# A change to a kernel

A Trainium2 kernel in raw Bass. Each change is traced through the code before it is run; then its result is given, and at the end why.

## The inputs

From the reference program:

~~~python
kernel_name = 'mk_flamingo_gated_d2_seqx_r4_42fb79'
~~~

The reference program's inputs, by name, type and shape:

~~~text
x: float32 [32, 128, 256]
ctx_1024: float32 [32, 128, 256]
fside_BxS2_0: float32 [32, 128]
g_xattn: float32 [2]
g_ffn: float32 [2]
L0_xattn_w_q: float32 [256, 256]
L0_xattn_b_q: float32 [256]
L0_xattn_w_k: float32 [256, 256]
L0_xattn_b_k: float32 [256]
L0_xattn_w_v: float32 [256, 256]
L0_xattn_b_v: float32 [256]
L0_xattn_w_o: float32 [256, 256]
L0_xattn_b_o: float32 [256]
L0_ffn_gamma: float32 [256]
L0_ffn_beta: float32 [256]
L0_ffn_Wg: float32 [8, 256]
L0_ffn_bg: float32 [8]
L0_ffn_W1: float32 [8, 1024, 256]
L0_ffn_b1: float32 [8, 1024]
L0_ffn_W2: float32 [8, 256, 1024]
L0_ffn_b2: float32 [8, 256]
L1_xattn_Wq: float32 [256, 256]
L1_xattn_Wk: float32 [256, 256]
L1_xattn_Wv: float32 [256, 256]
L1_xattn_Wo: float32 [256, 256]
L1_ffn_slot_query: float32 [1, 16, 256]
L1_ffn_d_Wq: float32 [256, 256]
L1_ffn_d_Wk: float32 [256, 256]
L1_ffn_d_Wv: float32 [256, 256]
L1_ffn_d_Wo: float32 [256, 256]
L1_ffn_d_bq: float32 [256]
L1_ffn_d_bk: float32 [256]
L1_ffn_d_bv: float32 [256]
L1_ffn_d_bo: float32 [256]
L1_ffn_c_Wq: float32 [256, 256]
L1_ffn_c_Wk: float32 [256, 256]
L1_ffn_c_Wv: float32 [256, 256]
L1_ffn_c_Wo: float32 [256, 256]
L1_ffn_c_bq: float32 [256]
L1_ffn_c_bk: float32 [256]
L1_ffn_c_bv: float32 [256]
L1_ffn_c_bo: float32 [256]
L1_ffn_e_ln_g: float32 [16, 256]
L1_ffn_e_ln_b: float32 [16, 256]
L1_ffn_e_W1: float32 [16, 256, 1024]
L1_ffn_e_b1: float32 [16, 1024]
L1_ffn_e_Wg: float32 [16, 256, 1024]
L1_ffn_e_bg: float32 [16, 1024]
L1_ffn_e_W2: float32 [16, 1024, 256]
L1_ffn_e_b2: float32 [16, 256]
~~~

## The kernel

This version passes the check below. Parts that the changes do not touch are left out, as marked.

~~~python
import itertools
from contextlib import ExitStack
import numpy as np
import concourse.bass as bass
from concourse import mybir
ALU = mybir.AluOpType
ACT = mybir.ActivationFunctionType
AX = mybir.AxisListType.X
F32 = mybir.dt.float32
I32 = mybir.dt.int32
U32 = mybir.dt.uint32
F32R = mybir.dt.float32r
BF16 = mybir.dt.bfloat16
P = 128
B, D, H = 32, 256, 16
DH = D // H
C = D // P
HC = H // C
G = 4
E0, F0 = 8, 1024
E1, F1, NS = 16, 1024, 16
UNITS = 2 * B + E0 - 1
RING = 2
SETS = 6
EARLY_SETS = 4
EARLY_PAIRS = 6
TOKENS = B * P
ROWS_EACH = TOKENS + P
DUMP = E0 * ROWS_EACH
ARENA = 33776
EPS = 1e-5
QSCALE = 0.25
CONSTS = {"ident": 128, "tri": 128, "mask8": 8, "iota8": 8, "thr": 32, "iotau": UNITS, "first": 8, "dsh": 8,
          "parity": 2, "pick": 4, "part": 2, "mine": 8, "mask16": 16, "lnmul": 2, "lnadd": 2}
WEIGHTS = ["q0", "k0", "v0", "o0", "q1", "k1", "v1", "o1", "dv", "do", "cq", "ck", "cv", "co"]
ROWS = ["bo0", "dbv", "dbo", "cbo"]
COLS = ["bq0", "bk0", "bv0", "dbq", "dbk", "cbq", "cbk", "cbv", "gamma", "beta"]
class Track:
    def __init__(self, sem, steps, items, base=0):
        self.sem, self.steps, self.items, self.base = sem, steps, items, base
    def at(self, item, step):
        if isinstance(item, int):
            item = min(item, self.items - 1)
        return item * len(self.steps) + (self.steps.index(step) + 1 + self.base)
def build(nc, a, out):
    ctx = ExitStack()
    with ctx:
        def sb(name, shape, dt=F32):
            return ctx.enter_context(nc.sbuf_tensor(name, shape, dt))
        def sem(name):
            return ctx.enter_context(nc.semaphore(name))
        def track(name, steps, items=B, base=0):
            return Track(sem(name), steps.split(), items, base)
        x_all = sb("x_all", [P, B + 1, D])
        w_sb = sb("w_sb", [P, len(WEIGHTS), C, D])
        row_sb = sb("row_sb", [P, len(ROWS), D])
        col_sb = sb("col_sb", [P, len(COLS), C])
        const = sb("const", [P, sum(CONSTS.values())])
        wg_sb = sb("wg_sb", [P, C, E0])
        bg_sb = sb("bg_sb", [P, E0])
        gates = sb("gates", [P, 4])
        tg = sb("tg", [P, 4])
        qcol = sb("qcol", [P, 3, C])
        eps_sb = sb("eps_sb", [P, 1])
        mhalf = sb("mhalf", [P, 1])
        ones = sb("ones", [P, P])
        bkm = sb("bkm", [P, C, 2])
        nbeta = sb("nbeta", [P, C])
        bvm = sb("bvm", [P, C, 2])
        pick = sb("pick", [P, 4, P], BF16)
        ident_b = sb("ident_b", [P, P], BF16)
        both_rows = sb("both_rows", [P, P], F32R)
        before_r = sb("before_r", [P, P], F32R)
# ... lines 74 to 78 left out
        top_idx = sb("top_idx", [P, B, 2])
        idx8 = sb("idx8", [P, 8], U32)
        slot_f = sb("slot_f", [P, 2, B])
        slot_i = sb("slot_i", [P, 2, B], I32)
        next_row = sb("next_row", [P, E0])
        wts = sb("wts", [P, 2, B])
# ... lines 85 to 91 stand in the diff
        at = 0
        for n, w in CONSTS.items():
            cv[n] = const[:, at:at + w]
            at += w
        w = {n: w_sb[:, i] for i, n in enumerate(WEIGHTS)}
        row = {n: row_sb[:, i] for i, n in enumerate(ROWS)}
        col = {n: col_sb[:, i] for i, n in enumerate(COLS)}
        place = [0]
        def carve(*shape):
            n = int(np.prod(shape))
            v = arena[:, place[0]:place[0] + n]
            place[0] += n
            if len(shape) > 1:
                names = [f"d{i}" for i in range(len(shape))]
                v = v.rearrange(f"p ({' '.join(names)}) -> p {' '.join(names)}", **dict(zip(names[1:], shape[1:])))
            return v
        def rounded(name, first, *shape):
            return nc.alloc_sbuf_tensor_at(name, [P, *shape], F32R, offset=arena_at + 4 * first)
        ctxT = carve(2, C, P)
        xh = carve(2, D)
# ... lines 112 to 114 left out
        pT = carve(G, 4 * P)
# ... lines 116 to 127 left out
        xn = carve(3, D)
# ... lines 129 to 140 left out
        both = rounded("both_r", place[0], E0)
# ... lines 142 to 148 left out
        ring_raw = carve(RING, 2 * C * F0)
# ... lines 150 to 161 left out
        ex = carve(B, E0)
# ... lines 163 to 175 left out
        fs_raw = carve(B // 8 * P)
        fs_rest = carve(B // 8 * P)
# ... lines 178 to 184 stand in the diff
        uprod = carve(UNITS, E0)
        uexp = carve(UNITS)
# ... lines 187 to 197 left out
        zero = arena[:, place[0]:place[0] + D]
# ... lines 199 to 204 left out
        wset = carve(EARLY_SETS, 4, F1)
# ... lines 206 to 232 left out
        def set_at(n):
            if n % SETS < EARLY_SETS:
                return wset[:, n % SETS]
            at = fifth if n % SETS == EARLY_SETS else sixth
            return arena[:, at:at + 4 * F1].rearrange("p (e f) -> p e f", e=4)
        dead = w_sb[:, 0:8].rearrange("p n c d -> p (n c d)")
        sel = dead[:, 0:4 * P].rearrange("p (t r) -> p t r", t=4)
        prep_w = w_sb[:, 0:2]
        slotT = dead[:, 2 * C * D:2 * C * D + C * NS].rearrange("p (c s) -> p c s", c=C)
        sqT = dead[:, 2 * C * D + C * NS:2 * C * D + 2 * C * NS].rearrange("p (c s) -> p c s", c=C)
        qbd = dead[:, 2 * C * D + 2 * C * NS:2 * C * D + 2 * C * NS + C * P].rearrange("p (c h s) -> p c h s", c=C, h=HC)
# ... lines 244 to 258 left out
        psS = ctx.enter_context(nc.psum_tensor("psS", [P, 2, 512], F32))
        psT = ctx.enter_context(nc.psum_tensor("psT", [P, 2, 512], F32))
        ps = [psS[:, 0, :], psS[:, 1, :], psT[:, 0, :], psT[:, 1, :]]
        ps += [ctx.enter_context(nc.psum_tensor(f"ps{i}", [P, 512], F32)) for i in range(4, 8)]
# ... lines 263 to 269 stand in the diff
        ld_x = [sem("ld_x0"), sem("ld_x1")]
        scat = [sem("scat0"), sem("scat1")]
        def before(eng, s, value):
            if not isinstance(value, int) or value > 0:
                eng.wait_ge(s, value)
        def settled(eng):
            eng.sem_inc(passed, 1)
        def dma_at(i, u, n=1):
            return (i - u) * (8 * n) + 16 * n
        def pipeline(eng, body, first=-2, last=B + 4, steady=(4, B - 2)):
# ... lines 280 to 286 left out
        def valid(i):
            return not isinstance(i, int) or 0 <= i < B
        a0_last, a1_last, m0_last, m1_last = {}, {}, {}, {}
        ld_prep, ld_set, ld_slots = sem("ld_prep"), [sem(f"ld_set{i}") for i in range(SETS)], sem("ld_slots")
        prep_p, prep_v = sem("prep_p"), sem("prep_v")
# ... lines 292 to 294 left out
        ld_ring = [sem(f"ld_ring{i}") for i in range(RING)]
        ld_ring_sw = [sem(f"ld_ring_sw{i}") for i in range(RING)]
        ring_ready, first_hi = sem("ring_ready"), sem("first_hi")
        def queries(pe, i, bank):
            for m in range(C):
                for c in range(C):
                    last = nc.tensor.matmul(ps[bank][:, m * D:(m + 1) * D], w["cq"][:, c, m * P:(m + 1) * P],
                                            x_all[:, 2 * i:2 * i + 2, c * P:(c + 1) * P], start=c == 0, stop=c == C - 1)
            last.then_inc(q_p.sem, 1)
        def queries_out(act, i, bank):
            act.wait_ge(q_p.sem, q_p.at(i, "q"))
            for m in range(C):
                last = nc.scalar.activation(x_all[:, 2 * i:2 * i + 2, m * P:(m + 1) * P],
# ... lines 308 to 313 stand in the diff
            wq, wk, wv, wo = (w[f"{c}{L}"] for c in "qkvo")
            ld_ctx = [sem(n + "ld_ctx0"), sem(n + "ld_ctx1")]
# ... lines 316 to 320 left out
            o_p = track(n + "o_p", "avT aT O")
# ... lines 322 to 325 left out
            ln_v = track(n + "ln_v", "stats mean xh")
# ... lines 327 to 329 left out
            if A:
                rt_p = track(n + "rt_p", "xnT lg")
                rk_p = track(n + "rk_p", "rank")
                rk_v = track(n + "rk_v", "oh both pos run ohp slot put")
                rt_a = track(n + "rt_a", "xnT")
                rt_v = track(n + "rt_v", "lg top idx keep")
                bias_g = track(n + "bias_g", "x")
                n2_v = track(n + "n2_v", "stats mean rv xn grow shift res")
                n2_g = track(n + "n2_g", "rstd")
            else:
# ... lines 340 to 346 left out
                x2_p = track(n + "x2_p", "pT av")
                x2_a = track(n + "x2_a", "pT")
                x2_v = track(n + "x2_v", "rz pn mask sum")
                st_x = [sem(n + "st_x0"), sem(n + "st_x1")]
# ... lines 351 to 373 stand in the diff
                        sp.dma_start(x_dram[k - 4], x_all[:, k - 3]).then_inc(st_x[k % 2], 16)
                    if A and valid(k + 4) and k + 4 >= 2:
                        before(sp, ln_v.sem, ln_v.at(k + 2, "stats"))
                        sp.dma_start(x_all[:, k + 5], a["x"][k + 4]).then_inc(ld_x[k % 2], 16)
                    if valid(k + 3) and k + 3 >= 2:
# ... lines 379 to 384 stand in the diff
            def tensor(pe):
                def scores(k, h):
# ... lines 387 to 419 left out
                    if valid(k - 1):
                        for j in range(4):
                            for b in range(2):
                                p = slice(32 * (2 - 2 * h + b), 32 * (2 - 2 * h + b) + 32)
# ... lines 424 to 449 stand in the diff
                    scores(k, 0)
                    if valid(k - 2):
                        pe.wait_ge(av_a.sem, av_a.at(k - 2, "av"))
                        before(pe, out_v.sem, out_v.at(k - 3, "x"))
                        for g in range(G):
                            last = nc.tensor.transpose(ps[7][:, g * P:(g + 1) * P], avS[:, g, :], cv["ident"])
                        last.then_inc(o_p.sem, 1)
                    if valid(k + 1):
                        pe.wait_ge(ld_ctx[(k + 1) % 2], dma_at(k + 1, (k + 1) % 2))
# ... lines 459 to 469 left out
                    if A and valid(k - 4):
                        pe.wait_ge(rk_v.sem, rk_v.at(k - 4, "both"))
# ... lines 472 to 476 left out
                        pe.wait_ge(n4_v.sem, n4_v.at(k - 4, "xh"))
# ... lines 478 to 482 left out
                        pe.wait_ge(ln_v.sem, ln_v.at(k + 1, "xh"))
# ... lines 484 to 497 left out
                    if A and valid(k - 3):
                        pe.wait_ge(n2_v.sem, n2_v.at(k - 3, "xn"))
                        before(pe, av_a.sem, av_a.at(k - 2, "av"))
                        before(pe, rk_v.sem, rk_v.at(k - 4, "run") if valid(k - 4) else 0)
# ... lines 502 to 513 left out
                    if not A and valid(k - 5):
                        pe.wait_ge(x2_v.sem, x2_v.at(k - 5, "pn"))
                        before(pe, pre_a.sem, pre_a.at(k + 1, "xT"))
                        for c in range(C):
                            last = nc.tensor.transpose(ps[5][:, c * P:(c + 1) * P], pn[:, c, :], cv["ident"])
# ... lines 519 to 524 stand in the diff
                                                        xT[:, c, :], start=c == 0, stop=c == C - 1)
                        last.then_inc(pre_p.sem, 1)
# ... lines 527 to 532 left out
                    if valid(k - 2):
# ... lines 534 to 537 left out
                        last.then_inc(o_p.sem, 1)
                    if not A and valid(k - 4):
                        before(pe, pre_a.sem, pre_a.at(k + 1, "V"))
                        before(pe, x2_a.sem, x2_a.at(k - 5, "pT"))
# ... lines 542 to 546 left out
                        pe.wait_ge(x2_a.sem, x2_a.at(k - 5, "pT"))
# ... lines 548 to 557 left out
                    if valid(k - 1):
# ... lines 559 to 561 left out
                        if A:
                            before(pe, rt_v.sem, rt_v.at(k - 3, "lg"))
                            before(pe, rk_v.sem, rk_v.at(k - 4, "run") if valid(k - 4) else 0)
                        else:
                            before(pe, x1_v.sem, x1_v.at(k - 4, "s1"))
                        for g in range(G):
                            for j in range(4):
                                last = nc.tensor.matmul(ps[4][32 * j:32 * (j + 1), g * P:(g + 1) * P],
# ... lines 570 to 577 stand in the diff
                            act.wait_ge(ld_ring[i], 16)
                        nc.scalar.copy(ring_hi[:, i, o:o + 512], ring_raw[:, i, o:o + 512]).then_inc(first_hi, 1)
                    if valid(k - 2):
                        act.wait_ge(av_p.sem, av_p.at(k - 2, "av"))
                        before(act, o_p.sem, o_p.at(k - 3, "avT"))
# ... lines 583 to 626 left out
                    if not A and valid(k - 5):
                        act.wait_ge(x2_p.sem, x2_p.at(k - 5, "pT"))
# ... lines 629 to 646 left out
            def vector(dve):
# ... lines 648 to 654 stand in the diff
                        dve.wait_ge(fs_v, 1)
                        nc.vector.scalar_tensor_tensor(out=fs_rest, in0=fs_part[:, :], scalar=cv["part"][:, 0:1], in1=fs_raw,
                                                       op0=ALU.mult, op1=ALU.add).then_inc(fs_v, 1)
                        dve.wait_ge(fs_v, 2)
                        nc.vector.tensor_copy(fs_part[:, :], fs_rest).then_inc(fs_v, 1)
# ... lines 660 to 674 stand in the diff
                        nc.vector.bn_stats(stat[:, 1, :], x_all[:, ln_i + 1]).then_inc(n2_v.sem, 1)
                    if A and valid(sl_i):
                        dve.wait_ge(rt_v.sem, rt_v.at(sl_i, "keep"))
                        nc.vector.tensor_tensor(oh2, top_idx[:, sl_i, :, None].to_broadcast([P, 2, E0]),
                                                cv["iota8"][:, None, :].to_broadcast([P, 2, E0]), ALU.is_equal)\
                            .then_inc(rk_v.sem, 1)
                        dve.wait_ge(rk_v.sem, rk_v.at(sl_i, "oh"))
                        before(dve, rk_p.sem, rk_p.at(sl_i - 1, "rank"))
                        nc.vector.tensor_tensor(both[:, :], oh2[:, 0, :], oh2[:, 1, :], ALU.add).then_inc(rk_v.sem, 1)
# ... lines 684 to 690 left out
                    if not A and valid(sl_i):
# ... lines 692 to 694 left out
                        before(dve, x2_p.sem, x2_p.at(sl_i - 1, "pT"))
# ... lines 696 to 746 left out
                        dve.wait_ge(rk_v.sem, rk_v.at(sl_i, "run"))
# ... lines 748 to 826 left out
                    if A and 8 <= k < 24:
                        i, o = (k - 8) // 8, (k - 8) % 8 * 512
                        dve.wait_ge(first_hi, k - 7)
                        last = nc.vector.tensor_tensor(ring_lo[:, i, o:o + 512], ring_raw[:, i, o:o + 512],
# ... lines 831 to 836 stand in the diff
                    pool.wait_ge(t.sem, t.at(i, vname))
# ... lines 838 to 850 left out
                for k in steps:
                    if not A and valid(k + 3) and k >= -1:
                        gather(k + 3)
                    if A and valid(k - 3):
# ... lines 855 to 863 stand in the diff
                        rsqrt(n4_g, 1, k - 3, "var", "rstd")
                    if valid(k + 2):
# ... lines 866 to 877 stand in the diff
                        for c in range(2):
                            nc.gpsimd.indirect_dma_start(
                                out=xs_dram[:, :],
# ... lines 881 to 889 stand in the diff
        dn_p = track("m0_dn_p", "y", UNITS, base=1)
        def routing():
# ... lines 892 to 903 stand in the diff
                def ue(v):
                    return v[:, None, :].to_broadcast([P, UNITS, E0])
# ... lines 906 to 913 stand in the diff
                nc.vector.tensor_reduce(nblk, blk, AX, ALU.add).then_inc(s, 1)
                dve.wait_ge(s, at("n"))
                nc.vector.tensor_tensor_scan(cend, ones[:, 0:E0], nblk, 0.0, ALU.mult, ALU.add).then_inc(s, 1)
                dve.wait_ge(s, at("end"))
# ... lines 918 to 920 left out
                tt(ucmp, cv["iotau"][:, :, None].to_broadcast([P, UNITS, E0]), ue(cend), ALU.is_ge).then_inc(s, 1)
                dve.wait_ge(s, at("cmp"))
                tt(uprod, ucmp, ue(dst), ALU.mult).then_inc(s, 1)
                nc.vector.tensor_reduce(uexp, ucmp, AX, ALU.add).then_inc(s, 1)
                dve.wait_ge(s, at("prod"))
                nc.vector.tensor_reduce(ustart, uprod, AX, ALU.add).then_inc(s, 1)
                dve.wait_ge(s, at("pick"))
# ... lines 928 to 930 left out
                ts(ulow, uexp, float(E0 - 1), None, ALU.min).then_inc(s, 1)
                ts(unit_s[:, :], ufirst[0:1, :], float(DUMP), None, ALU.min).then_inc(s, 1)
                dve.wait_ge(s, at("least"))
                nc.vector.tensor_copy(unit_e[:, :], ulow[0:1, :]).then_inc(s, 1)
                tt(ex, top_val[:, :, :], top_val[:, :, 0, None].to_broadcast([P, B, E0]), ALU.subtract).then_inc(s, 1)
            def scalar(act):
                act.wait_ge(route_v.sem, route_v.at(0, "ex"))
                nc.scalar.activation(ex.rearrange("p b e -> p (b e)"), ex.rearrange("p b e -> p (b e)"), ACT.Exp)\
                    .then_inc(route_a, 1)
# ... lines 940 to 948 left out
            link(nc.vector.scalar_tensor_tensor(out=shift2, in0=shift, scalar=float(P), in1=cv["first"],
                                                op0=ALU.mult, op1=ALU.add))
# ... lines 951 to 964 left out
        def moe0():
# ... lines 966 to 983 left out
            def sync(sp):
                def first_row(j):
                    return sp.value_load(unit_s[0:1, j:j + 1], min_val=0, max_val=DUMP)
                def rows_in(j):
                    sp.dma_start(xs[:, j % 2, :], xs_dram[bass.ds(first_row(j), P), :]).then_inc(ld_xs[j % 2], 16)
# ... lines 989 to 995 stand in the diff
                for j in range(UNITS + 1):
# ... lines 997 to 999 left out
                    if j == UNITS:
                        sp.wait_ge(b1_v.sem, b1_v.at(UNITS - 1, "h1"))
                        for i in range(2):
                            sp.dma_start(ctxT[:, i].rearrange("p c t -> p (c t)"), a["ctxT"][i])\
                                .then_inc(a1_last["ctx"][i], 16)
# ... lines 1005 to 1007 left out
            def gpsimd(pool):
                pool.sem_inc(dn_p.sem, dn_p.base)
                pool.wait_ge(route_v.sem, route_v.at(0, "wait"))
                for e in range(RING, E0):
# ... lines 1012 to 1015 left out
                    pool.dma_start(ring_raw[:, r, :], a["w12"][e]).then_inc(ld_ring_sw[r], 16)
# ... lines 1017 to 1022 left out
            def tensor(pe):
                def expert(j):
                    return nc.values_load_multi_w_load_instructions(unit_e[0:1, j:j + 1], engines=[pe.engine],
                                                                    min_val=0, max_val=E0 - 1)[1][0]
# ... lines 1027 to 1032 left out
                pe.wait_ge(route_v.sem, route_v.at(0, "unit_e"))
# ... lines 1034 to 1078 left out
            def scalar(act):
                for j in range(-1, UNITS + 1):
                    u = j % 2
                    if ok(j - 1):
                        for q, bank in ((0, 3), (1, 4)):
                            act.wait_ge(tp_p.sem, tp_p.at(j - 1, "ab"[q]))
                            before(act, dn_p.sem, dn_p.at(j - 2, "y") if j >= 2 else 0)
                            nc.scalar.copy(hT_hi[:, 4 * q:4 * q + 4, :], ps[bank][:, :]).then_inc(tp_a.sem, 1)
                    if ok(j + 1):
                        act.wait_ge(x_p.sem, x_p.at(j + 1, "x"))
                        before(act, up_p.sem, up_p.at(j - 1, "h1"))
                        for c in range(C):
                            last = nc.scalar.activation(xT_hi[:, 1 - u, c, :], ps[0][:, c * P:(c + 1) * P], ACT.Identity,
                                                        bias=col["beta"][:, c:c + 1], scale=col["gamma"][:, c:c + 1])
                        last.then_inc(x_a.sem, 1)
                        act.wait_ge(x_a.sem, x_a.at(j + 1, "hi"))
                        before(act, x_v.sem, x_v.at(j, "lo"))
                        for c in range(C):
                            last = nc.scalar.activation(xoff[:, c, :], xT_hi[:, 1 - u, c, :], ACT.Identity,
                                                        bias=nbeta[:, c:c + 1])
                        last.then_inc(x_a.sem, 1)
                    if ok(j):
                        for h in range(2):
                            act.wait_ge(b1_v.sem, b1_v.at(j, f"h{h}"))
                            v = hid[:, u, h * 512:(h + 1) * 512]
                            nc.scalar.activation(v, v, ACT.Gelu).then_inc(ge_a.sem, 1)
# ... lines 1105 to 1394 left out
        def combine():
            n = "c_"
            N = B // 2
# ... lines 1398 to 1449 left out
                        before(pe, t_a.sem, t_a.at(i - 2, "pT"))
# ... lines 1451 to 1460 left out
                        pe.wait_ge(t_a.sem, t_a.at(i - 1, "pT"))
# ... lines 1462 to 1469 left out
            def scalar(act):
                def values(q, half):
                    act.wait_ge(v_p.sem, v_p.at(q, "v"))
                    before(act, o_p.sem, o_p.at(2 * q - 3, "o"))
                    for j in (2 * half, 2 * half + 1):
                        nc.scalar.copy(cvo[:, q % 2, j].rearrange("p c d -> p (c d)"), ps[3 + j][:, :]).then_inc(v_a.sem, 1)
                values(0, 0)
                values(0, 1)
                for i in range(N + 1):
                    if ok(i - 1):
                        act.wait_ge(t_p.sem, t_p.at(i - 1, "pT"))
                        before(act, o_p.sem, o_p.at(i - 3, "o"))
                        nc.scalar.copy(cpT[:, (i - 1) % 2].rearrange("p c t -> p (c t)"), ps[2][:, :]).then_inc(t_a.sem, 1)
                    if ok(i):
                        act.wait_ge(s_v.sem, s_v.at(i, "sub"))
                        v = csc[:, i % 2].rearrange("p b d -> p (b d)")
                        nc.scalar.activation(v, v, ACT.Exp).then_inc(e_a.sem, 1)
                    if i % 2 == 1 and i < N - 1:
                        values((i + 1) // 2, 0)
                    if i % 2 == 0 and 2 <= i < N:
                        values(i // 2, 1)
            def vector(dve):
                for i in range(N + 2):
# ... lines 1493 to 1509 left out
                    if ok(i):
# ... lines 1511 to 1517 left out
                        before(dve, t_p.sem, t_p.at(i - 1, "pT"))
                        nc.vector.tensor_tensor(heads(cpn), heads(e), r[:, :, None].to_broadcast([P, 2 * H, NS]), ALU.mult)\
                            .then_inc(p_v.sem, 1)
            def gpsimd(pool):
                pool.wait_ge(m1_last["kv"].sem, m1_last["kv"].at(B // 8 - 1, "k"))
                for i in range(N):
                    before(pool, s_p.sem, s_p.at(i - 2, "s"))
                    for b in range(2):
                        turn = HC - 2 * ((2 * i + b) % 4)
                        last = nc.gpsimd.tensor_tensor(ckb[:, i % 2, b],
                                                       kT[:, :, None, :, 2 * i + b].to_broadcast([P, C, HC, NS]),
                                                       cv["mask16"][:, None, turn:turn + HC, None].to_broadcast([P, C, HC, NS]),
                                                       ALU.mult)
                    last.then_inc(k_g.sem, 1)
# ... lines 1532 to 1551 stand in the diff
                nc.vector.memset(eps_sb[:, :], EPS)
# ... lines 1553 to 1600 stand in the diff
                def chained(n):
                    def program(e):
                        for p in of[n]:
                            p(e)
                    return program
                if of[0]:
                    block.sync(chained(0))
                if of[1]:
                    block.tensor(chained(1))
                if of[2]:
                    block.scalar(chained(2))
                if of[3]:
# ... lines 1613 to 1620 stand in the diff
        return m.reshape(-1, P, m.shape[-1]).transpose(1, 0, 2).reshape(P, -1)
# ... lines 1622 to 1624 left out
    squares = [f["L0_xattn_w_q"], f["L0_xattn_w_k"], f["L0_xattn_w_v"][:, heads], f["L0_xattn_w_o"][heads],
               f["L1_xattn_Wq"].T, f["L1_xattn_Wk"].T, f["L1_xattn_Wv"].T[:, heads], f["L1_xattn_Wo"].T[heads],
               f[p + "d_Wv"], f[p + "d_Wo"], f[p + "c_Wq"], f[p + "c_Wk"], f[p + "c_Wv"], f[p + "c_Wo"]]
    rows = [f["L0_xattn_b_o"], f[p + "d_bv"], f[p + "d_bo"], f[p + "c_bo"]]
    cols = [f["L0_xattn_b_q"], f["L0_xattn_b_k"], f["L0_xattn_b_v"][heads], f[p + "d_bq"], f[p + "d_bk"], f[p + "c_bq"], f[p + "c_bk"], f[p + "c_bv"],
            f["L0_ffn_gamma"], f["L0_ffn_beta"]]
    t = np.arange(P)
    const = np.concatenate([np.eye(P), t[:, None] < t[None, :], t[:, None] // DH == np.arange(HC),
# ... lines 1633 to 1641 left out
    w12 = np.concatenate([
# ... lines 1643 to 1687 left out
~~~

## The check

Each version is built for the chip and then run in the instruction-level simulator with its race detector on. The run must end, and the outputs must be finite and agree with the reference within bounds. A version can fail by a data race, a semaphore race, a deadlock, NaN or inf, wrong values, a read of memory that it has not written, or a refusal by the build. The simulator fills memory that was never written with NaN and refuses most reads of bytes that still belong to an earlier tile. The race detector takes semaphore waits and drains, with what follows from them, as order. Queue order serves between TensorE's matmuls and transposes, except in the row-tile case below; on another engine it does not order a compute instruction's write after an earlier compute instruction's read, whatever the distance. It also counts as data races, when nothing orders them, two engines on one PSUM bank and 32-partition quadrant, reads included; two matmuls from different row tiles of one tiling mode into one bank and quadrant; and two Pool instructions in which different Q7 cores both read or both write the same 16 partitions, the cores being counted from each operand's start partition. A wait on an engine's compute instruction covers its earlier compute instructions. Most reads of SBUF or PSUM bytes last written under another tensor's name are refused, padding included.

## Change 1, to the kernel above

~~~diff
--- before.py
+++ after.py
@@ -85,7 +85,6 @@
         unit_e = sb("unit_e", [1, UNITS], I32)
         unit_s = sb("unit_s", [1, UNITS], I32)
         cend_i = sb("cend_i", [1, E0], I32)
-        next_i = sb("next_i", [1, E0], I32)
         arena_at = nc.sbuf_base
         arena = sb("arena", [P, ARENA])
         cv = {}
@@ -178,7 +177,6 @@
         fs_part = nc.alloc_sbuf_tensor_at("fs_part", [P, B // 8 * P], BF16, offset=arena_at + 4 * place[0])
         place[0] = route_at
         cnt = carve(E0)
-        cnt_w = carve(E0)
         blk = carve(E0, B)
         dst = carve(E0)
         ucmp = carve(UNITS, E0)
@@ -263,7 +261,8 @@
         xs_dram = nc.dram_tensor("xs_rows", (DUMP + P, D), F32, kind="Internal").ap()
         x_dram = nc.dram_tensor("x_end_rows", (B, P, D), F32, kind="Internal").ap()
         ys_dram = nc.dram_tensor("ys_rows", (UNITS * P, D), F32, kind="Internal").ap()
-        ld_const, zeroed, tails = sem("ld_const"), sem("zeroed"), sem("tails")
+        ld_const, zeroed = sem("ld_const"), [sem("zeroed0"), sem("zeroed1")]
+        zero_dump, ld_kv, ld_q, ld_first = sem("zero_dump"), sem("ld_kv"), sem("ld_q"), sem("ld_first")
         ld_w = sem("ld_w")
         passed = sem("passed")
         setup_v, setup_a, setup_p = sem("setup_v"), sem("setup_a"), sem("setup_p")
@@ -308,6 +307,42 @@
                                             ps[bank][:, m * D:(m + 1) * D].rearrange("p (b t) -> p b t", b=2),
                                             ACT.Identity, bias=qcol[:, 2, m:m + 1], scale=QSCALE)
             last.then_inc(q_a.sem, 1)
+        xn_columns = xn.rearrange("p i d -> p (i d)")[:, 0:4 * P].rearrange("p (n t) -> p n t", n=4)
+        def folded(pe):
+            pe.wait_ge(setup_v, 4)
+            pe.wait_ge(ld_const, 16 * 5)
+            for c in range(C):
+                nc.tensor.matmul(ps[7][:, 0:D], xn_columns[:, c, :], w["o0"][:, c, :], start=c == 0, stop=c == C - 1)
+            for c in range(C):
+                last = nc.tensor.matmul(ps[7][:, D:D + E0], xn_columns[:, C + c, :], wg_sb[:, c, :],
+                                        start=c == 0, stop=c == C - 1)
+            last.then_inc(setup_p, 1)
+        def tables(dve):
+            dve.wait_ge(ld_const, 16 * 5)
+            nc.vector.tensor_copy(next_row[:, :], cv["first"])
+            nc.vector.tensor_tensor(bvm[:, :, :], col["cbv"][:, :, None].to_broadcast([P, C, 2]),
+                                    cv["parity"][:, None, :].to_broadcast([P, C, 2]), ALU.mult)
+            nc.vector.tensor_scalar(nbeta[:, :], col["beta"], -1.0, None, ALU.mult)
+            for n, name in ((1, "dbq"), (2, "cbq")):
+                nc.vector.tensor_scalar(qcol[:, n, :], col[name], QSCALE, None, ALU.mult)
+            for c in range(C):
+                nc.vector.tensor_scalar(xn_columns[:, C + c, :], ones[:, :], col["beta"][:, c:c + 1], None, ALU.mult)
+                last = nc.vector.tensor_scalar(xn_columns[:, c, :], ones[:, :], col["bv0"][:, c:c + 1], None, ALU.mult)
+            last.then_inc(setup_v, 1)
+            for j in range(4):
+                nc.vector.tensor_scalar(pick[:, j, :], ones[:, :], cv["pick"][:, j:j + 1], None, ALU.mult)
+            nc.vector.tensor_copy(both_rows[:, :], ones[:, :])
+            nc.vector.tensor_copy(before_r[:, :], cv["tri"])
+        def folded_rows(dve):
+            dve.wait_ge(setup_p, 1)
+            nc.vector.tensor_tensor(row["bo0"], ps[7][:, 0:D], row["bo0"], ALU.add).then_inc(setup_v, 1)
+            nc.vector.tensor_tensor(bg_sb[:, :], ps[7][:, D:D + E0], bg_sb[:, :], ALU.add)
+            for c in range(C):
+                nc.vector.tensor_scalar(wg_sb[:, c, :], wg_sb[:, c, :], col["gamma"][:, c:c + 1], None, ALU.mult)
+            dve.wait_ge(setup_a, 1)
+            nc.vector.tensor_scalar(row["cbo"], row["cbo"], tg[:, 3:4], None, ALU.mult)
+            dve.wait_ge(setup_v, 5)
+            nc.vector.tensor_scalar(row["bo0"], row["bo0"], tg[:, 0:1], None, ALU.mult).then_inc(setup_v, 1)
         def attention(L):
             n = f"a{L}_"
             A = L == 0
@@ -351,23 +386,23 @@
                 end_g = track(n + "end_g", "x")
                 a1_last.update(ctx=ld_ctx, v=x2_v, o=out_v, m=m_a, s=s_p)
             steps = range(-2, B + 4 if A else B + 5)
+            if A:
+                a0_last.update(ctx=ld_ctx)
             def sync(sp):
-                for i in range(2 if A else 0):
-                    sp.dma_start(ctxT[:, i].rearrange("p c t -> p (c t)"), a["ctxT"][i]).then_inc(ld_ctx[i], 16)
                 for k in steps:
                     if A and k == B:
                         sp.wait_ge(pre_p.sem, pre_p.at(B - 1, "Q"))
                         for n_, name in enumerate(("dq", "dkT")):
                             sp.dma_start(prep_w[:, n_].rearrange("p c d -> p (c d)"), a[name]).then_inc(ld_prep, 16)
                         sp.dma_start(slotT, a["slotT"].rearrange("p (c s) -> p c s", c=C)).then_inc(ld_prep, 16)
-                    if A and 0 <= k < RING:
-                        sp.dma_start(ring_raw[:, k, :], a["w12"][k]).then_inc(ld_ring[k], 16)
-                    if A and k == RING:
+                    if A and 4 <= k < 4 + RING:
+                        sp.dma_start(ring_raw[:, k - 4, :], a["w12"][k - 4]).then_inc(ld_ring[k - 4], 16)
+                    if A and k == 8:
                         sp.dma_start(w_sb[:, 4:].rearrange("p n c d -> p (n c d)"), a["weights"][:, 4 * C * D:])\
                             .then_inc(ld_w, 16)
-                    if not A and 0 <= k < EARLY_SETS:
-                        sp.dma_start(set_at(k).rearrange("p e f -> p (e f)"), a["wset"][k]).then_inc(ld_set[k], 16)
-                    if not A and k == EARLY_SETS:
+                    if not A and 3 <= k < 3 + EARLY_SETS:
+                        sp.dma_start(set_at(k - 3).rearrange("p e f -> p (e f)"), a["wset"][k - 3]).then_inc(ld_set[k - 3], 16)
+                    if not A and k == 3 + EARLY_SETS:
                         sp.dma_start(dead[:, 0:12 * P], a["slots"]).then_inc(ld_slots, 16)
                     if not A and valid(k - 4):
                         sp.wait_ge(end_g.sem, end_g.at(k - 4, "x"))
@@ -379,6 +414,10 @@
                         i = k + 3
                         before(sp, pre_p.sem, pre_p.at(k + 1, "V"))
                         sp.dma_start(ctxT[:, i % 2].rearrange("p c t -> p (c t)"), a["ctxT"][i]).then_inc(ld_ctx[i % 2], 16)
+                    if A and valid(k):
+                        before(sp, zeroed[k % 2], dma_at(k - 2, k % 2) if k >= 2 else 0)
+                        sp.dma_start(xs_dram[0:DUMP, :].rearrange("(e r) d -> r e d", e=E0)[k * P:(k + 1) * P],
+                                     zero[:, None, :].to_broadcast([P, E0, D])).then_inc(zeroed[k % 2], 16)
                 if not A:
                     for s in st_x:
                         sp.wait_ge(s, 8 * B)
@@ -424,26 +463,12 @@
                                 last = nc.tensor.matmul(psT[:, b, j * P:(j + 1) * P], pick[p, j, :], mT[p, :],
                                                         start=False, stop=j == 3, skip_group_check=True)
                         last.then_inc(st_p.sem, 1)
+                if A:
+                    pe.wait_ge(ld_first, 32)
+                    pe.wait_ge(ld_kv, 16)
+                else:
+                    pe.wait_ge(ld_w, 16)
                 for k in steps:
-                    if A and k == B + 2:
-                        pe.wait_ge(ld_prep, 48)
-                        for m in range(C):
-                            for c in range(C):
-                                last = nc.tensor.matmul(ps[2][:, m * NS:(m + 1) * NS], prep_w[:, 0, c, m * P:(m + 1) * P],
-                                                        slotT[:, c, :], start=c == 0, stop=c == C - 1)
-                        last.then_inc(prep_p, 1)
-                    if A and k == B + 3:
-                        pe.wait_ge(prep_v, 3)
-                        for c in range(C):
-                            for m in range(C):
-                                last = nc.tensor.matmul(ps[1][:, c * D + m * P:c * D + (m + 1) * P],
-                                                        prep_w[:, 1, m, c * P:(c + 1) * P],
-                                                        qbd[:, m, :, :].rearrange("p h s -> p (h s)"), start=True, stop=True)
-                        last.then_inc(prep_p, 1)
-                        for m in range(C):
-                            last = nc.tensor.matmul(ps[2][:, m:m + 1], qbd[:, m, :, :].rearrange("p h s -> p (h s)"),
-                                                    col["dbk"][:, m:m + 1], start=True, stop=True)
-                        last.then_inc(prep_p, 1)
                     if not A and k == B + 4:
                         pe.wait_ge(m_a.sem, m_a.at(B - 1, "mT"))
                         queries(pe, 0, 6)
@@ -519,6 +544,8 @@
                         last.then_inc(x2_p.sem, 1)
                     if valid(k + 1):
                         pe.wait_ge(pre_a.sem, pre_a.at(k + 1, "xT"))
+                        if A and k == -1:
+                            pe.wait_ge(ld_q, 16)
                         for m in range(C):
                             for c in range(C):
                                 last = nc.tensor.matmul(ps[6][:, m * P:(m + 1) * P], wq[:, c, m * P:(m + 1) * P],
@@ -570,8 +597,34 @@
                                                         vz[:, (k - 1) % 3, 4 * g + j, :, :], pT[:, g, j * P:(j + 1) * P],
                                                         start=True, stop=True)
                         last.then_inc(av_p.sem, 1)
+                    if A and k == 0:
+                        folded(pe)
+                    if A and k == B + 2:
+                        pe.wait_ge(ld_prep, 48)
+                        for m in range(C):
+                            for c in range(C):
+                                last = nc.tensor.matmul(ps[2][:, m * NS:(m + 1) * NS], prep_w[:, 0, c, m * P:(m + 1) * P],
+                                                        slotT[:, c, :], start=c == 0, stop=c == C - 1)
+                        last.then_inc(prep_p, 1)
+                    if A and k == B + 3:
+                        pe.wait_ge(prep_v, 3)
+                        for c in range(C):
+                            for m in range(C):
+                                last = nc.tensor.matmul(ps[1][:, c * D + m * P:c * D + (m + 1) * P],
+                                                        prep_w[:, 1, m, c * P:(c + 1) * P],
+                                                        qbd[:, m, :, :].rearrange("p h s -> p (h s)"), start=True, stop=True)
+                        last.then_inc(prep_p, 1)
+                        for m in range(C):
+                            last = nc.tensor.matmul(ps[2][:, m:m + 1], qbd[:, m, :, :].rearrange("p h s -> p (h s)"),
+                                                    col["dbk"][:, m:m + 1], start=True, stop=True)
+                        last.then_inc(prep_p, 1)
             def scalar(act):
+                if A:
+                    act.wait_ge(setup_v, 3)
                 for k in steps:
+                    if A and k == 1:
+                        act.wait_ge(ld_const, 16 * 5)
+                        nc.scalar.activation(tg[:, :], gates[:, :], ACT.Tanh).then_inc(setup_a, 1)
                     if A and 8 <= k < 24:
                         i, o = (k - 8) // 8, (k - 8) % 8 * 512
                         if o == 0:
@@ -648,7 +701,7 @@
                 if not A:
                     nc.vector.memset(m2[:, :, :, :].rearrange("p g e j -> p (g e j)"), 0.0)
                 for k in steps:
-                    if A and k == 1:
+                    if A and k == 3:
                         dve.wait_ge(ld_fs, 32)
                         nc.vector.tensor_copy(mine[:, :], cv["mine"])
                         nc.vector.tensor_copy(fs_part[:, :], fs_raw).then_inc(fs_v, 1)
@@ -660,15 +713,10 @@
                         dve.wait_ge(fs_v, 3)
                         nc.vector.scalar_tensor_tensor(out=fs3[:, :, :].rearrange("p n t -> p (n t)"), in0=fs_part[:, :],
                                                        scalar=cv["part"][:, 1:2], in1=fs_rest, op0=ALU.mult, op1=ALU.add)
-                    if A and k == B + 2:
-                        dve.wait_ge(prep_p, 1)
-                        for m in range(C):
-                            nc.vector.tensor_scalar(sqT[:, m, :], ps[2][:, m * NS:(m + 1) * NS], QSCALE, qcol[:, 1, m:m + 1],
-                                                    ALU.mult, ALU.add).then_inc(prep_v, 1)
-                        dve.wait_ge(prep_v, 2)
-                        nc.vector.tensor_tensor(qbd, sqT[:, :, None, :].to_broadcast([P, C, HC, NS]),
-                                                cv["mask8"][:, None, :, None].to_broadcast([P, C, HC, NS]), ALU.mult)\
-                            .then_inc(prep_v, 1)
+                    if A and k == 0:
+                        tables(dve)
+                    if A and k == 2:
+                        folded_rows(dve)
                     cur, nxt, out_i, ln_i, rt_i, sl_i = k, k + 2, k - 2, k - 3, k - (3 if A else 4), k - (4 if A else 5)
                     if A and valid(ln_i):
                         dve.wait_ge(out_v.sem, out_v.at(ln_i, "x"))
@@ -831,6 +879,15 @@
                                                        ring_hi[:, i, o:o + 512], ALU.subtract)
                         if o == 7 * 512:
                             last.then_inc(ring_ready, 1)
+                    if A and k == B + 2:
+                        dve.wait_ge(prep_p, 1)
+                        for m in range(C):
+                            nc.vector.tensor_scalar(sqT[:, m, :], ps[2][:, m * NS:(m + 1) * NS], QSCALE, qcol[:, 1, m:m + 1],
+                                                    ALU.mult, ALU.add).then_inc(prep_v, 1)
+                        dve.wait_ge(prep_v, 2)
+                        nc.vector.tensor_tensor(qbd, sqT[:, :, None, :].to_broadcast([P, C, HC, NS]),
+                                                cv["mask8"][:, None, :, None].to_broadcast([P, C, HC, NS]), ALU.mult)\
+                            .then_inc(prep_v, 1)
             def gpsimd(pool):
                 def rsqrt(t, j, i, vname, rname):
                     nc.gpsimd.tensor_tensor(rstd[:, j, 0:1], mv[:, j, 1:2], eps_sb[:, :], ALU.add).then_inc(t.sem, 1)
@@ -855,9 +912,6 @@
                         pool.wait_ge(n2_v.sem, n2_v.at(k - 3, "rv"))
                         before(pool, n2_v.sem, n2_v.at(k - 4, "shift"))
                         nc.gpsimd.tensor_tensor(rq, rv, mhalf[:, :].to_broadcast([P, 2]), ALU.pow).then_inc(n2_g.sem, 1)
-                    if A and valid(k + 1):
-                        pool.wait_ge(ln_v.sem, ln_v.at(k + 1, "xh"))
-                        nc.gpsimd.tensor_tensor(x_all[:, k + 2], x_all[:, k + 2], row["bo0"], ALU.add).then_inc(bias_g.sem, 1)
                     if not A and valid(k - 3):
                         pool.wait_ge(n4_v.sem, n4_v.at(k - 3, "mean"))
                         before(pool, n4_v.sem, n4_v.at(k - 4, "xh"))
@@ -866,12 +920,16 @@
                         pool.wait_ge(ln_v.sem, ln_v.at(k + 2, "mean"))
                         before(pool, ln_v.sem, ln_v.at(k + 1, "xh"))
                         rsqrt(ln_g, 0, k + 2, "var", "rstd")
+                    if A and valid(k - 1):
+                        if k == 1:
+                            pool.wait_ge(setup_v, 6)
+                        pool.wait_ge(ln_v.sem, ln_v.at(k - 1, "xh"))
+                        nc.gpsimd.tensor_tensor(x_all[:, k], x_all[:, k], row["bo0"], ALU.add).then_inc(bias_g.sem, 1)
                     if not A and valid(k - 4):
                         pool.wait_ge(n4_v.sem, n4_v.at(k - 4, "xh"))
                         nc.gpsimd.tensor_tensor(x_all[:, k - 3], x_all[:, k - 3], row["cbo"], ALU.add).then_inc(end_g.sem, 1)
                     if A and valid(k - 4):
-                        if k == 4:
-                            pool.wait_ge(zeroed, 16)
+                        pool.wait_ge(zeroed[k % 2], dma_at(k - 4, k % 2))
                         if valid(k - 1):
                             pool.wait_ge(st_p.sem, st_p.at(k - 1, "b"))
                         pool.wait_ge(rk_v.sem, rk_v.at(k - 4, "put"))
@@ -881,9 +939,9 @@
                                 out_offset=bass.IndirectOffsetOnAxis(ap=idx_put[:, k % 2, c:c + 1].bitcast(U32), axis=0),
                                 in_=xn[:, (k - 4) % 3, :], in_offset=None).then_inc(scat[k % 2], 16)
             if A:
-                a0_last["run"], a0_last["o"] = rk_v, o_p
+                a0_last.update(run=rk_v, o=o_p)
             return sync, tensor, scalar, vector, gpsimd
-        route_v = track("route_v", "first count rows blk n end wait dst cmp prod uexp pick start least unit_s unit_e ex", 1)
+        route_v = track("route_v", "first blk n end wait dst cmp prod uexp pick start least unit_s unit_e ex", 1)
         route_a = sem("route_a")
         slot_v = sem("slot_v")
         ld_b1, ld_b2 = sem("ld_b1"), sem("ld_b2")
@@ -892,12 +950,6 @@
             def sync(sp):
                 sp.wait_ge(a0_last["o"].sem, a0_last["o"].at(B - 1, "O"))
                 sp.dma_start(b1_sb.rearrange("p e f -> p (e f)"), a["b1"].partition_broadcast(P)).then_inc(ld_b1, 16)
-                sp.wait_ge(route_v.sem, route_v.at(0, "rows"))
-                rows = nc.values_load_multi_w_load_instructions(next_i[0:1, 0:E0], engines=[sp.engine],
-                                                                min_val=0, max_val=DUMP)[1]
-                for e in range(E0):
-                    sp.dma_start(xs_dram[bass.ds(rows[e], P), :], zero[:, :])\
-                        .then_inc(tails, 16)
             def vector(dve):
                 tt, ts = nc.vector.tensor_tensor, nc.vector.tensor_scalar
                 s, at = route_v.sem, lambda step: route_v.at(0, step)
@@ -906,8 +958,6 @@
                 dve.wait_ge(a0_last["run"].sem, a0_last["run"].at(B - 1, "run"))
                 tt(cnt, next_row[:, :], cv["first"], ALU.subtract).then_inc(s, 1)
                 dve.wait_ge(s, at("first"))
-                nc.vector.tensor_copy(next_i[:, :], next_row[0:1, :]).then_inc(s, 1)
-                nc.vector.tensor_copy(cnt_w, cnt).then_inc(s, 1)
                 tt(blk, cnt[:, :, None].to_broadcast([P, E0, B]), cv["thr"][:, None, :].to_broadcast([P, E0, B]),
                    ALU.is_gt).then_inc(s, 1)
                 dve.wait_ge(s, at("blk"))
@@ -989,7 +1039,7 @@
                 sp.wait_ge(route_v.sem, route_v.at(0, "unit_e"))
                 for s in scat:
                     sp.wait_ge(s, 16 * B)
-                sp.wait_ge(tails, 16 * E0)
+                sp.wait_ge(zero_dump, 16)
                 rows_in(0)
                 rows_in(1)
                 sp.dma_start(b2_sb.rearrange("p e d -> p (e d)"), a["b2"].partition_broadcast(P)).then_inc(ld_b2, 16)
@@ -1532,20 +1582,26 @@
             return sync, tensor, scalar, vector, gpsimd
         def setup():
             def sync(sp):
+                ctx_in = a0_last["ctx"]
+                squares = a["weights"]
                 sp.dma_start(x_all[:, 1], a["x"][0]).then_inc(ld_x[0], 16)
+                sp.dma_start(w_sb[:, 1:3].rearrange("p n c d -> p (n c d)"), squares[:, C * D:3 * C * D]).then_inc(ld_kv, 16)
+                sp.dma_start(ctxT[:, 0].rearrange("p c t -> p (c t)"), a["ctxT"][0]).then_inc(ctx_in[0], 16)
+                sp.dma_start(const[:, :], a["const"]).then_inc(ld_first, 16)
+                sp.dma_start(col_sb[:, :, :].rearrange("p n c -> p (n c)"), a["cols"]).then_inc(ld_first, 16)
+                sp.dma_start(w_sb[:, 0].rearrange("p c d -> p (c d)"), squares[:, 0:C * D]).then_inc(ld_q, 16)
                 sp.dma_start(x_all[:, 2], a["x"][1]).then_inc(ld_x[1], 16)
-                for dst, src in ((const[:, :], a["const"]),
-                                 (w_sb[:, 0:4].rearrange("p n c d -> p (n c d)"), a["weights"][:, 0:4 * C * D]),
-                                 (col_sb[:, :, :].rearrange("p n c -> p (n c)"), a["cols"]),
+                sp.dma_start(ctxT[:, 1].rearrange("p c t -> p (c t)"), a["ctxT"][1]).then_inc(ctx_in[1], 16)
+                for dst, src in ((w_sb[:, 3].rearrange("p c d -> p (c d)"), squares[:, 3 * C * D:4 * C * D]),
                                  (wg_sb[:, :, :].rearrange("p c e -> p (c e)"), a["wg"]),
-                                 (row_sb[:, :, :].rearrange("p n d -> p (n d)"), a["rows"].partition_broadcast(P)),
+                                 (gates[:, :], a["gates"].partition_broadcast(P)),
                                  (bg_sb[:, :], a["bg"].partition_broadcast(P)),
-                                 (gates[:, :], a["gates"].partition_broadcast(P))):
+                                 (row_sb[:, :, :].rearrange("p n d -> p (n d)"), a["rows"].partition_broadcast(P))):
                     sp.dma_start(dst, src).then_inc(ld_const, 16)
                 sp.dma_start(fs_raw, a["fside"]).then_inc(ld_fs, 16)
                 sp.dma_start(fsT[:, :], a["fsideT"]).then_inc(ld_fs, 16)
                 sp.wait_ge(setup_v, 1)
-                sp.dma_start(xs_dram[DUMP:DUMP + P, :], zero[:, :]).then_inc(zeroed, 16)
+                sp.dma_start(xs_dram[DUMP:DUMP + P, :], zero[:, :]).then_inc(zero_dump, 16)
             def vector(dve):
                 nc.vector.memset(zero[:, :], 0.0).then_inc(setup_v, 1)
                 nc.vector.memset(ones[:, :], 1.0).then_inc(setup_v, 1)
@@ -1553,48 +1609,12 @@
                 nc.vector.memset(mhalf[:, :], -0.5)
                 nc.vector.memset(vz[:, :, :, 1, :], 1.0)
                 nc.vector.memset(m2[:, :, :, :].rearrange("p g e j -> p (g e j)"), 0.0)
-                dve.wait_ge(ld_const, 16 * 7)
-                nc.vector.tensor_copy(next_row[:, :], cv["first"])
+                dve.wait_ge(ld_first, 32)
+                nc.vector.tensor_scalar(qcol[:, 0, :], col["bq0"], QSCALE, None, ALU.mult)
                 nc.vector.tensor_copy(ident_b[:, :], cv["ident"])
                 nc.vector.tensor_tensor(bkm[:, :, :], col["bk0"][:, :, None].to_broadcast([P, C, 2]),
-                                        cv["parity"][:, None, :].to_broadcast([P, C, 2]), ALU.mult)
-                nc.vector.tensor_tensor(bvm[:, :, :], col["cbv"][:, :, None].to_broadcast([P, C, 2]),
-                                        cv["parity"][:, None, :].to_broadcast([P, C, 2]), ALU.mult)
-                nc.vector.tensor_scalar(nbeta[:, :], col["beta"], -1.0, None, ALU.mult)
-                for n, name in enumerate(("bq0", "dbq", "cbq")):
-                    nc.vector.tensor_scalar(qcol[:, n, :], col[name], QSCALE, None, ALU.mult)
-                dve.wait_ge(setup_v, 2)
-                nc.vector.tensor_copy(both_rows[:, :], ones[:, :])
-                for j in range(4):
-                    nc.vector.tensor_scalar(pick[:, j, :], ones[:, :], cv["pick"][:, j:j + 1], None, ALU.mult)
-                nc.vector.tensor_copy(before_r[:, :], cv["tri"])
-                for c in range(C):
-                    nc.vector.tensor_scalar(pT[:, C + c, 0:P], ones[:, :], col["beta"][:, c:c + 1], None, ALU.mult)
-                    last = nc.vector.tensor_scalar(pT[:, c, 0:P], ones[:, :], col["bv0"][:, c:c + 1], None, ALU.mult)
-                last.then_inc(setup_v, 1)
-                dve.wait_ge(setup_p, 1)
-                nc.vector.tensor_tensor(row["bo0"], ps[0][:, 0:D], row["bo0"], ALU.add).then_inc(setup_v, 1)
-                dve.wait_ge(setup_p, 2)
-                nc.vector.tensor_tensor(bg_sb[:, :], ps[1][:, 0:E0], bg_sb[:, :], ALU.add)
-                for c in range(C):
-                    nc.vector.tensor_scalar(wg_sb[:, c, :], wg_sb[:, c, :], col["gamma"][:, c:c + 1], None, ALU.mult)
-                dve.wait_ge(setup_v, 4)
-                dve.wait_ge(setup_a, 1)
-                nc.vector.tensor_scalar(row["bo0"], row["bo0"], tg[:, 0:1], None, ALU.mult)
-                nc.vector.tensor_scalar(row["cbo"], row["cbo"], tg[:, 3:4], None, ALU.mult)
-            def tensor(pe):
-                pe.wait_ge(setup_v, 3)
-                pe.wait_ge(ld_const, 16 * 7)
-                for c in range(C):
-                    last = nc.tensor.matmul(ps[0][:, 0:D], pT[:, c, 0:P], w["o0"][:, c, :], start=c == 0, stop=c == C - 1)
-                last.then_inc(setup_p, 1)
-                for c in range(C):
-                    last = nc.tensor.matmul(ps[1][:, 0:E0], pT[:, C + c, 0:P], wg_sb[:, c, :], start=c == 0, stop=c == C - 1)
-                last.then_inc(setup_p, 1)
-            def scalar(act):
-                act.wait_ge(ld_const, 16 * 7)
-                nc.scalar.activation(tg[:, :], gates[:, :], ACT.Tanh).then_inc(setup_a, 1)
-            return sync, tensor, scalar, vector, None
+                                        cv["parity"][:, None, :].to_broadcast([P, C, 2]), ALU.mult).then_inc(setup_v, 1)
+            return sync, None, None, vector, None
         def run(*stages):
             with nc.Block() as block:
                 of = [[s[n] for s in stages if s[n]] for n in range(5)]
@@ -1613,8 +1633,8 @@
                     block.vector(chained(3))
                 if of[4]:
                     block.gpsimd(chained(4))
-        run(setup())
-        run(attention(0), routing(), moe0(), attention(1), moe1(), combine())
+        stages = attention(0), routing(), moe0(), attention(1), moe1(), combine()
+        run(setup(), *stages)
 def arrange(i):
     f = {k: np.ascontiguousarray(v) for k, v in i.items()}
     def chunks(m):
~~~

### Trace

1. Hunks in order.
- `next_i`, `cnt_w` go; later arena carves move down 8 floats.
- `zeroed` becomes two semaphores; `zero_dump, ld_kv, ld_q, ld_first` are new; `tails` goes.
- `folded`, `tables`, `folded_rows` appear, using `xn_columns`, `ps[7]`, `setup_v`, `setup_p`.
- Sync: `ctxT` loads move to setup; ring, `ld_w` and `ld_set` loads come later; each `k` zeroes 128 rows per expert of `xs_dram`.
- Tensor: entry waits; prep matmuls move to iteration end; `ld_q` wait at k = -1; `folded` at k = 0.
- Scalar: `setup_v` 3 at entry; tanh at k = 1.
- Vector: side features to k = 3, `tables` at 0, `folded_rows` at 2, prep to iteration end.
- Pool: bias add moves from item k+1 to k-1; scatter waits `zeroed[k % 2]`.
- Routing loses the rows and tails; `moe0` waits `zero_dump`.
- Setup loads are split, its PE and ACT parts go, and all stages share one block.

2. Counts. `ld_const` has five loads (`w_sb[:, 3]`, `wg`, `gates`, `bg`, rows), matching `16 * 5`. `ld_first` has two, matching 32. `setup_v`: `zero` 1, `ones` 2, `bkm` 3, last `xn_columns` write 4, first `bo0` write 5, scaled `bo0` 6. Waits for 1, 3, 4, 5 and 6 all match. `route_v` loses "count rows" together with the two increments.

3. Name order in Python: setup uses `a0_last["ctx"]`. `stages = attention(0), ...` runs before `run(setup(), *stages)`, and `a0_last.update(ctx=ld_ctx)` is in `attention`. It closes.

4. Zero fill. Item k writes rows k*128 to k*128+127 of each of 8 experts; k = 0..31 covers 4096 of 4224 rows. Can a unit read the rest? An expert gets at most 4096 rows and units start at multiples of 128, so the last real unit ends at 4095. Unused units read `DUMP`, zeroed under `zero_dump`. Counts: for item 6, `dma_at(6, 0)` = 64, the fourth even DMA. The issuer waits for DMA k-2 of that parity first, so increments of two DMAs never mix.
Can a zeroing DMA overwrite scattered rows? After item i an expert's positions are below (i+1)*128, and block k > i starts at k*128; addresses are disjoint. Scatter i waits for its own block, and earlier blocks were waited for by earlier scatters. `moe0` waits for the scatters, hence for the zeroing. It closes.

5. With the block boundary gone, who orders setup writes against first reads? `ident` and columns: PE waits `ld_first` 32 and `ld_kv`. `wq` waits `ld_q` at k = -1, where the first Q is made. ACT's `setup_v` 3 covers `qcol[:, 0]`, `ident_b` and `bkm`, which DVE wrote after `ld_first`. Pool's `eps_sb` is used after `ln_v` "mean", a later DVE instruction. `both_rows` and `before_r` are used by PE after `rk_v` "both", in iterations past k = 0. `pick` is written after increment 4, so `folded`'s wait does not cover it; its first use, for item 0 at k = 1, takes `mT` from item 0's maxima. The lines carrying that are left out; by the variable `cur = k` they should lie after `tables` on DVE.

6. `tables` reads `ones`, and the old self-wait `setup_v` 2 is gone. DVE's own layer norm waits for items 0 and 1 come at k = -2 and -1; those lines are left out, but `ln_v`'s three dependent steps need them. No failure is printed here.

7. `xn_columns` covers 512 of `xn`'s 768 floats. PE reads them at k = 0 after `setup_v` 4. DVE first writes `xn` for item 0 at k = 3, after `wait_ge(setup_p, 1)` at k = 2. That wait also orders the gamma scaling of `wg_sb` after PE's read. PE's later `wg_sb` use waits `n2_v` "xn" of item 0, after `folded_rows` on DVE. It closes.

8. Pool and DVE cycle? Pool at k = 1 runs the rsqrt for item 3, then waits `setup_v` 6. DVE reaches 6 at the top of k = 2, needing item 3's rstd (already issued), `setup_p` 1 (PE end of k = 0) and `setup_a` 1 (ACT start of k = 1). Item 0's residual at DVE k = 2 needs `bias_g` and follows `folded_rows`. Placing the bias after the rsqrt prevents the cycle. No deadlock.

9. PSUM bank 7. PE at the end of k = 0 writes `ps[7][:, 0:D]` and `[:, D:D + E0]`. The second `start` clears the whole bank's written bits, as the Trainium skill's PSUM page states, but the first group is complete, so nothing is lost. DVE reads both at k = 2: `nc.vector.tensor_tensor(row["bo0"], ps[7][:, 0:D], ...)` and the `bg_sb` add.
The next printed writer is PE at k = 2: `nc.tensor.transpose(ps[7][:, g * P:(g + 1) * P], avS[:, g, :], cv["ident"])`, all 512 columns. Which wait puts it after DVE's reads?

10. Waits before that transpose: `av_a.at(0, "av")`, then `before(pe, out_v.sem, out_v.at(k - 3, "x"))`. The latter is item -1, a value of at most 0, so `before` emits no wait. The `av_a` increment is ACT's copy near the start of ACT's k = 2, after PE's `av` of item 0 at the end of PE's k = 1. ACT's earlier printed step is tanh at k = 1, which waits only for loads. PE never waits for `setup_v` 5 or 6; only Pool waits for 6.

11. Could an indirect chain supply it? It must come from a DVE instruction after the reads at the top of k = 2. `scores(2, 0)` precedes the transposes and does item 1's subtraction, which needs item 1's maxima, DVE work with `cur = 1`. PE's `ln_v.at(k + 1, "xh")` at k = 1 is item 2, made at DVE k = 0. Pool's `bias_g` of item 0 does follow 6, but its printed consumer is the residual, after the transposes. DVE's item 0 output at k = 2 consumes these transposes, so it cannot order them. Parts of `scores` and the ACT body are left out; by the printed schedule they use DVE items of k = 1 or earlier.

12. Consequence: PE may write bank 7 while DVE reads it, in all quadrants. The Trainium skill's PSUM page calls for semaphore guarding by bank and quadrant. Real timing may separate them, but DVE's `wait_ge(setup_p, 1)` orders only the earlier PE write before the read.

13. Prep at k = B+2: DVE waits `prep_p` 1, and PE at B+3 waits `prep_v` 3 before rewriting `ps[2]`. Running it after the rank work removes waiting rather than adding a cycle. `ld_w` is now waited for by PE at the second attention's entry. These close.

14. Counts, zero fill and the Pool cycle hold. The one open access is DVE's read of `ps[7]` in `folded_rows` against PE's transpose of item 0 at k = 2, whose only guard is void on that trip. A data race on bank 7 is the forecast, with the remaining doubt in the left-out waits of `scores` and ACT.

Verdict before the run: it fails with a data race (chance of passing: 36 in 100).

### Result

The version failed with a data race.

~~~text
PsumBankConflict: PSUM bank conflict (core 0): PE WRITE(ps7) and the earlier DVE READ(ps7) both use PSUM bank 7, partitions 0-31, and nothing orders them: the earlier instruction is DVE instruction #50 and engine PE is only synchronized with DVE instructions through #47.
Prior Instruction I-26296 : DVE TensorTensor out=[dt.float32@bg_sb_set:[[8, 128], [1, 8]]] in=[dt.float32@ps7_set+256:[[512, 128], [1, 8]], dt.float32@bg_sb_set:[[8, 128], [1, 8]]] op=AluOpType.add 
Current Instruction I-1872 :  PE Matmult wait:S[a0_av_a]>=1 out=[dt.float32@ps7_set:[[512, 128], [1, 128]]] in=[dt.float32@const_set:[[427, 128], [1, 128]], dt.float32@arena_set+7168:[[33776, 128], [1, 128]]] start_tensor_calc=True stop_tensor_calc=True is_transpose=True tile_size=(128, 128) tile_position=(0, 0) 
  Fi
~~~

## Trying a fix

Step 12 already found this: PE's transpose into `ps7` waits only for `a0_av_a`, so PE is synchronized through DVE #47, short of #50, `folded_rows`' read into `bg_sb`. The repair must supply a `setup_v` 6 wait at k = 2, which covers both reads.

~~~diff
--- before.py
+++ after.py
@@ -476,4 +476,6 @@
                     if valid(k - 2):
                         pe.wait_ge(av_a.sem, av_a.at(k - 2, "av"))
+                        if A and k == 2:
+                            pe.wait_ge(setup_v, 6)
                         before(pe, out_v.sem, out_v.at(k - 3, "x"))
                         for g in range(G):
~~~

The sixth `setup_v` increment follows both bank 7 reads on DVE, and no count changes. `folded_rows` needs PE's k = 0 and ACT's tanh at k = 1, both earlier than this wait, so no cycle is visible. A left-out DVE wait at k = 1 for later PE work could still deadlock, and a second race may have been hidden. Both seem less likely than a pass. Chance of passing: 82 in 100.

The patched version passed the check.

The run confirms that the wait for `setup_v` 6 orders PE's transposes after both reads of bank 7, and that it neither deadlocks nor uncovers another race; the patched version was not run on a chip. It is a real order and cures the fault. It reaches a little past the reads, to the `wg_sb`, `cbo` and `bo0` scalings. The wait for 6 is not the only repair, as "must" in the try suggests: an increment on the `bg_sb` add, waited for by PE, would also cover both reads.

## Why change 1 failed

The deciding rule, on the Trainium skill's PSUM page, is that two engines on one bank and quadrant need an order. Before the change setup read `ps[0]` and `ps[1]` in its own block, through `run(setup())`, ahead of the attention block. By that page, overlapping accesses on a chip raise `PSUM_COLLISION` and mostly give the reader wrong data; whether they overlap here was not run on a chip.

The trace in hindsight. The forecast before the first run was right. Steps 9 to 11 decided it.

One detail is false: step 11 speaks of a printed consumer of `bias_g`, but no wait on `bias_g` is printed, and the residual named there and in step 8 lies in left-out lines. The forecast does not change with it.

Recounted: `setup_v` reaches 6 at the scaled `bo0`, the fourth even zeroing DMA gives 64, and 4096 of 4224 rows per expert are filled.

Step 6 (the dropped self-wait), the `pick` part of step 5 and step 11 rested on left-out lines. The message settles step 11. The patched version keeps `tables` unchanged and passes, which settles the other two doubts for the check only.

To carry over. When setup work moves into a running pipeline and borrows one of its PSUM banks, find the accesses to that bank by other engines before and after the borrowed ones, reads included, and check, at the first trip's item numbers, that waits order them, directly or through other engines; a `before` whose value there is not above 0 emits no wait.
